# First-chunk schedule of the last interaction-weight pieces, and separation of the tower-weight loads from the hot-id load on the scalar queue

A Trainium2 kernel in raw Bass, reviewed for correctness before it was run.

## The reference

~~~python
import numpy as np
import jax
import jax.numpy as jnp
def _softmax(x, axis=-1):
    return jax.nn.softmax(x, axis=axis)
def _gelu(x):
    return jax.nn.gelu(x, approximate=True)
def _silu(x):
    return jax.nn.silu(x)
def _sigmoid(x):
    return jax.nn.sigmoid(x)
def _layernorm(x, axis=-1, eps=1e-05):
    m = jnp.mean(x, axis=axis, keepdims=True)
    v = jnp.var(x, axis=axis, keepdims=True)
    return (x - m) / jnp.sqrt(v + eps)
def _scatter_add(tgt, idx, src, axis=0):
    return tgt.at[idx].add(src)
def _segment_sum(src, seg, n):
    return jax.ops.segment_sum(src, seg, n)
kernel_name = 'mk_dlrm_tower_d1_rec_r8_61b547'
def setup_inputs(seed: int=0):
    np.random.seed(seed)
    _w = jnp.asarray
    def _rec_inputs():
        import jax
        import jax.numpy as jnp
        _tk = jax.random.key(seed)
        dense_ctx = jax.random.normal(jax.random.fold_in(_tk, 190), (2048, 16), jnp.float32)
        ids = jnp.stack([jax.random.randint(jax.random.fold_in(_tk, 200 + f), (2048,), 0, v, jnp.int32) for f, v in enumerate([12500, 1000, 12500, 12500, 12500, 1000, 1000, 1250, 12500, 12500, 125000, 12500, 125000, 12500, 12500, 1250, 125000, 12500, 1250, 12500, 12500, 125000, 1250, 1250, 125000, 1250, 1250, 1000, 125000, 12500, 1000, 1250, 1000, 12500, 1250, 1250, 12500, 1250, 1000, 12500])], axis=1)
        tbl_0 = 0.05 * jax.random.normal(jax.random.fold_in(_tk, 500 + 0), (12500, 32), jnp.float32)
        tbl_1 = 0.05 * jax.random.normal(jax.random.fold_in(_tk, 500 + 1), (1000, 32), jnp.float32)
        tbl_2 = 0.05 * jax.random.normal(jax.random.fold_in(_tk, 500 + 2), (12500, 32), jnp.float32)
        tbl_3 = 0.05 * jax.random.normal(jax.random.fold_in(_tk, 500 + 3), (12500, 32), jnp.float32)
        tbl_4 = 0.05 * jax.random.normal(jax.random.fold_in(_tk, 500 + 4), (12500, 32), jnp.float32)
        tbl_5 = 0.05 * jax.random.normal(jax.random.fold_in(_tk, 500 + 5), (1000, 32), jnp.float32)
        tbl_6 = 0.05 * jax.random.normal(jax.random.fold_in(_tk, 500 + 6), (1000, 32), jnp.float32)
        tbl_7 = 0.05 * jax.random.normal(jax.random.fold_in(_tk, 500 + 7), (1250, 32), jnp.float32)
        tbl_8 = 0.05 * jax.random.normal(jax.random.fold_in(_tk, 500 + 8), (12500, 32), jnp.float32)
        tbl_9 = 0.05 * jax.random.normal(jax.random.fold_in(_tk, 500 + 9), (12500, 32), jnp.float32)
        tbl_10 = 0.05 * jax.random.normal(jax.random.fold_in(_tk, 500 + 10), (125000, 32), jnp.float32)
        tbl_11 = 0.05 * jax.random.normal(jax.random.fold_in(_tk, 500 + 11), (12500, 32), jnp.float32)
        tbl_12 = 0.05 * jax.random.normal(jax.random.fold_in(_tk, 500 + 12), (125000, 32), jnp.float32)
        tbl_13 = 0.05 * jax.random.normal(jax.random.fold_in(_tk, 500 + 13), (12500, 32), jnp.float32)
        tbl_14 = 0.05 * jax.random.normal(jax.random.fold_in(_tk, 500 + 14), (12500, 32), jnp.float32)
        tbl_15 = 0.05 * jax.random.normal(jax.random.fold_in(_tk, 500 + 15), (1250, 32), jnp.float32)
        tbl_16 = 0.05 * jax.random.normal(jax.random.fold_in(_tk, 500 + 16), (125000, 32), jnp.float32)
        tbl_17 = 0.05 * jax.random.normal(jax.random.fold_in(_tk, 500 + 17), (12500, 32), jnp.float32)
        tbl_18 = 0.05 * jax.random.normal(jax.random.fold_in(_tk, 500 + 18), (1250, 32), jnp.float32)
        tbl_19 = 0.05 * jax.random.normal(jax.random.fold_in(_tk, 500 + 19), (12500, 32), jnp.float32)
        tbl_20 = 0.05 * jax.random.normal(jax.random.fold_in(_tk, 500 + 20), (12500, 32), jnp.float32)
        tbl_21 = 0.05 * jax.random.normal(jax.random.fold_in(_tk, 500 + 21), (125000, 32), jnp.float32)
        tbl_22 = 0.05 * jax.random.normal(jax.random.fold_in(_tk, 500 + 22), (1250, 32), jnp.float32)
        tbl_23 = 0.05 * jax.random.normal(jax.random.fold_in(_tk, 500 + 23), (1250, 32), jnp.float32)
        tbl_24 = 0.05 * jax.random.normal(jax.random.fold_in(_tk, 500 + 24), (125000, 32), jnp.float32)
        tbl_25 = 0.05 * jax.random.normal(jax.random.fold_in(_tk, 500 + 25), (1250, 32), jnp.float32)
        tbl_26 = 0.05 * jax.random.normal(jax.random.fold_in(_tk, 500 + 26), (1250, 32), jnp.float32)
        tbl_27 = 0.05 * jax.random.normal(jax.random.fold_in(_tk, 500 + 27), (1000, 32), jnp.float32)
        tbl_28 = 0.05 * jax.random.normal(jax.random.fold_in(_tk, 500 + 28), (125000, 32), jnp.float32)
        tbl_29 = 0.05 * jax.random.normal(jax.random.fold_in(_tk, 500 + 29), (12500, 32), jnp.float32)
        tbl_30 = 0.05 * jax.random.normal(jax.random.fold_in(_tk, 500 + 30), (1000, 32), jnp.float32)
        tbl_31 = 0.05 * jax.random.normal(jax.random.fold_in(_tk, 500 + 31), (1250, 32), jnp.float32)
        tbl_32 = 0.05 * jax.random.normal(jax.random.fold_in(_tk, 500 + 32), (1000, 32), jnp.float32)
        tbl_33 = 0.05 * jax.random.normal(jax.random.fold_in(_tk, 500 + 33), (12500, 32), jnp.float32)
        tbl_34 = 0.05 * jax.random.normal(jax.random.fold_in(_tk, 500 + 34), (1250, 32), jnp.float32)
        tbl_35 = 0.05 * jax.random.normal(jax.random.fold_in(_tk, 500 + 35), (1250, 32), jnp.float32)
        tbl_36 = 0.05 * jax.random.normal(jax.random.fold_in(_tk, 500 + 36), (12500, 32), jnp.float32)
        tbl_37 = 0.05 * jax.random.normal(jax.random.fold_in(_tk, 500 + 37), (1250, 32), jnp.float32)
        tbl_38 = 0.05 * jax.random.normal(jax.random.fold_in(_tk, 500 + 38), (1000, 32), jnp.float32)
        tbl_39 = 0.05 * jax.random.normal(jax.random.fold_in(_tk, 500 + 39), (12500, 32), jnp.float32)
        _rk = jax.random.fold_in(_tk, 7)
        W_top1 = 0.0354441 * jax.random.normal(jax.random.fold_in(_tk, 801), (796, 512), jnp.float32)
        W_top2 = 0.0441942 * jax.random.normal(jax.random.fold_in(_tk, 802), (512, 256), jnp.float32)
        W_top3 = 0.0625 * jax.random.normal(jax.random.fold_in(_tk, 803), (256, 1), jnp.float32)
        b_top1 = jnp.zeros((512,), jnp.float32)
        b_top2 = jnp.zeros((256,), jnp.float32)
        return (dense_ctx, ids, tbl_0, tbl_1, tbl_2, tbl_3, tbl_4, tbl_5, tbl_6, tbl_7, tbl_8, tbl_9, tbl_10, tbl_11, tbl_12, tbl_13, tbl_14, tbl_15, tbl_16, tbl_17, tbl_18, tbl_19, tbl_20, tbl_21, tbl_22, tbl_23, tbl_24, tbl_25, tbl_26, tbl_27, tbl_28, tbl_29, tbl_30, tbl_31, tbl_32, tbl_33, tbl_34, tbl_35, tbl_36, tbl_37, tbl_38, tbl_39, W_top1, b_top1, W_top2, b_top2, W_top3)
    dense_ctx, ids, tbl_0, tbl_1, tbl_2, tbl_3, tbl_4, tbl_5, tbl_6, tbl_7, tbl_8, tbl_9, tbl_10, tbl_11, tbl_12, tbl_13, tbl_14, tbl_15, tbl_16, tbl_17, tbl_18, tbl_19, tbl_20, tbl_21, tbl_22, tbl_23, tbl_24, tbl_25, tbl_26, tbl_27, tbl_28, tbl_29, tbl_30, tbl_31, tbl_32, tbl_33, tbl_34, tbl_35, tbl_36, tbl_37, tbl_38, tbl_39, W_top1, b_top1, W_top2, b_top2, W_top3 = _rec_inputs()
    def _L0_rec_setup():
        import jax, jax.numpy as jnp
        import numpy as np
        NUM_FIELDS = 40
        _I_IDX, _J_IDX = np.triu_indices(NUM_FIELDS, k=1)
        key = jax.random.key(seed)
        k1, k2 = jax.random.split(key)
        batch, num_fields, embed_dim = (1024, NUM_FIELDS, 32)
        num_interactions = num_fields * (num_fields - 1) // 2
        embeddings = jax.random.normal(k1, (batch, num_fields, embed_dim), dtype=jnp.float32)
        W = jax.random.normal(k2, (num_interactions, embed_dim, embed_dim), dtype=jnp.float32)
        return {'embeddings': embeddings, 'W': W}
    _L0_rec_all = _L0_rec_setup()
    _L0_rec_in = {k: v for k, v in _L0_rec_all.items() if k in ('W',)}
    del _L0_rec_all
    return {'dense_ctx': dense_ctx, 'ids': ids, 'tbl_0': tbl_0, 'tbl_1': tbl_1, 'tbl_2': tbl_2, 'tbl_3': tbl_3, 'tbl_4': tbl_4, 'tbl_5': tbl_5, 'tbl_6': tbl_6, 'tbl_7': tbl_7, 'tbl_8': tbl_8, 'tbl_9': tbl_9, 'tbl_10': tbl_10, 'tbl_11': tbl_11, 'tbl_12': tbl_12, 'tbl_13': tbl_13, 'tbl_14': tbl_14, 'tbl_15': tbl_15, 'tbl_16': tbl_16, 'tbl_17': tbl_17, 'tbl_18': tbl_18, 'tbl_19': tbl_19, 'tbl_20': tbl_20, 'tbl_21': tbl_21, 'tbl_22': tbl_22, 'tbl_23': tbl_23, 'tbl_24': tbl_24, 'tbl_25': tbl_25, 'tbl_26': tbl_26, 'tbl_27': tbl_27, 'tbl_28': tbl_28, 'tbl_29': tbl_29, 'tbl_30': tbl_30, 'tbl_31': tbl_31, 'tbl_32': tbl_32, 'tbl_33': tbl_33, 'tbl_34': tbl_34, 'tbl_35': tbl_35, 'tbl_36': tbl_36, 'tbl_37': tbl_37, 'tbl_38': tbl_38, 'tbl_39': tbl_39, 'W_top1': W_top1, 'b_top1': b_top1, 'W_top2': W_top2, 'b_top2': b_top2, 'W_top3': W_top3, 'L0_rec_W': _L0_rec_in['W']}
def reference(dense_ctx, ids, tbl_0, tbl_1, tbl_2, tbl_3, tbl_4, tbl_5, tbl_6, tbl_7, tbl_8, tbl_9, tbl_10, tbl_11, tbl_12, tbl_13, tbl_14, tbl_15, tbl_16, tbl_17, tbl_18, tbl_19, tbl_20, tbl_21, tbl_22, tbl_23, tbl_24, tbl_25, tbl_26, tbl_27, tbl_28, tbl_29, tbl_30, tbl_31, tbl_32, tbl_33, tbl_34, tbl_35, tbl_36, tbl_37, tbl_38, tbl_39, W_top1, b_top1, W_top2, b_top2, W_top3, L0_rec_W):
    import jax
    import jax.numpy as jnp
    def _L0_rec_ref(embeddings, W):
        import jax, jax.numpy as jnp
        import numpy as np
        NUM_FIELDS = 40
        _I_IDX, _J_IDX = np.triu_indices(NUM_FIELDS, k=1)
        vi = embeddings[:, _I_IDX, :]
        vj = embeddings[:, _J_IDX, :]
        return jnp.einsum('bke,kef,bkf->bk', vi, W, vj)
    e = jnp.stack([tbl_0[ids[:, 0]], tbl_1[ids[:, 1]], tbl_2[ids[:, 2]], tbl_3[ids[:, 3]], tbl_4[ids[:, 4]], tbl_5[ids[:, 5]], tbl_6[ids[:, 6]], tbl_7[ids[:, 7]], tbl_8[ids[:, 8]], tbl_9[ids[:, 9]], tbl_10[ids[:, 10]], tbl_11[ids[:, 11]], tbl_12[ids[:, 12]], tbl_13[ids[:, 13]], tbl_14[ids[:, 14]], tbl_15[ids[:, 15]], tbl_16[ids[:, 16]], tbl_17[ids[:, 17]], tbl_18[ids[:, 18]], tbl_19[ids[:, 19]], tbl_20[ids[:, 20]], tbl_21[ids[:, 21]], tbl_22[ids[:, 22]], tbl_23[ids[:, 23]], tbl_24[ids[:, 24]], tbl_25[ids[:, 25]], tbl_26[ids[:, 26]], tbl_27[ids[:, 27]], tbl_28[ids[:, 28]], tbl_29[ids[:, 29]], tbl_30[ids[:, 30]], tbl_31[ids[:, 31]], tbl_32[ids[:, 32]], tbl_33[ids[:, 33]], tbl_34[ids[:, 34]], tbl_35[ids[:, 35]], tbl_36[ids[:, 36]], tbl_37[ids[:, 37]], tbl_38[ids[:, 38]], tbl_39[ids[:, 39]]], axis=1)
    z = _L0_rec_ref(e, L0_rec_W)
    z = z.reshape(z.shape[0], -1)
    h = jnp.concatenate([z, dense_ctx], axis=1)
    h = jnp.maximum(h @ W_top1 + b_top1, 0.0)
    h = jnp.maximum(h @ W_top2 + b_top2, 0.0)
    y = h @ W_top3
    return y
_drawn_inputs = setup_inputs
def setup_inputs(seed=0):
    import zlib
    import numpy as np
    out = dict(_drawn_inputs(seed))
    spreads = {'b_top1': (0.0, 0.1), 'b_top2': (0.0, 0.1)}
    factors = {}
    for name, (base, spread) in spreads.items():
        noise = np.random.default_rng([zlib.crc32(name.encode()), seed]).standard_normal(out[name].shape)
        drawn = base * np.exp(spread * noise) if base else spread * noise
        out[name] = jnp.asarray(drawn.astype(out[name].dtype))
    for name, factor in factors.items():
        out[name] = (out[name] * factor).astype(out[name].dtype)
    return out
~~~

## The kernel before

This version passed the check below.

~~~python
from contextlib import ExitStack
import numpy as np
import concourse.bass as bass
from concourse import mybir
F32 = mybir.dt.float32
F32R = mybir.dt.float32r
I32 = mybir.dt.int32
BF16 = mybir.dt.bfloat16
F16 = mybir.dt.float16
ALU = mybir.AluOpType
ACT = mybir.ActivationFunctionType
P = 128
FIELDS = 40
E = 32
PER = P // E
GROUPS = FIELDS // PER
NB = 256
TILES = NB // P
HALF = 2
QUADS = 4
UNITS = []
for _c in range(GROUPS):
    _n = PER * (_c + 1) - (1 if _c else 0)
    UNITS += [(_c, list(range(_s, min(_s + 4, _n)))) for _s in range(0, _n, 4)]
_c, _fields = UNITS.pop()
UNITS += [(_c, _fields[:2]), (_c, _fields[2:])]
NU = len(UNITS)
UNIT_END = [sum(1 for c, _ in UNITS if c <= g) for g in range(GROUPS)]
BATCHES = NU // 2
Z_SLOTS = E // PER
Z_BANKS = -(-BATCHES // Z_SLOTS)
T_SLOTS = 2
PROD_SLOTS = 4
HOT = 8
GATHERED = [g for g in range(GROUPS) if g != HOT]
ROW_SLOTS = 9
E_SLOTS = 5
UNIT_START = [0] + UNIT_END[:-1]
LEAD = 8
AHEAD = sum(1 for u in UNIT_START if u < LEAD)
APART = 3
H1_TILES = 4
H2_TILES = 2
assert AHEAD < E_SLOTS and GROUPS % E_SLOTS == 0
assert NU % PROD_SLOTS == 0 and NU % T_SLOTS == 0
assert GROUPS % 2 == 0 and len(GATHERED) * TILES % ROW_SLOTS == 0 and Z_BANKS % 2 == 0
GROUP_TILES = [PER * (c + 1) - (1 if c else 0) for c in range(GROUPS)]
W_TILES = sum(GROUP_TILES)
KB = 2 * Z_BANKS - 1
LAST_BANK = BATCHES - (Z_BANKS - 1) * Z_SLOTS
assert HALF * LAST_BANK == Z_SLOTS
DENSE_AT = [E * q + E - 2 * PER for q in (1, 3)]
DENSE_ROWS = 2 * PER
assert [len(fields) for _, fields in UNITS[-2:]] == [2, 1]
LAYER1_PARTS = [[(half, m) for half in range(2 if zb < Z_BANKS - 1 else 1) for m in range(H1_TILES)]
                for zb in range(Z_BANKS)]
LAYER2_PARTS = [(m, j) for m in range(H2_TILES) for j in range(H1_TILES)]
LAYER1_STEPS = [("layer1", zb, p) for zb in range(Z_BANKS) for p in range(len(LAYER1_PARTS[zb]))]
LAYER1_AT = [29, 30, 31, 33, 34, 35, 36, 38] + [39, 41, 42, 43, 45, 46, 48, 49] + [52, 53, 54, 55]
TAIL = ([("red", BATCHES - 1)] + LAYER1_STEPS[len(LAYER1_AT):]
        + [("layer2", 0, p) for p in range(len(LAYER2_PARTS))] + [("layer3", 0)])
TAIL_AT = [1] + [0, 2, 2, 3, 4, 4, 5, 6] + [9, 9, 10, 11, 12, 12, 13, 14] + [16]
assert len(TAIL) == len(TAIL_AT)
BLOCKS = 8
HOT_SLOTS = 2
TABLE_PARTS = 3
IDS_AT = 15
ONE_HOT_AT = UNIT_START[HOT] - LEAD - BLOCKS - 2
PIECE_TILES = 12
PIECES = -(-W_TILES // PIECE_TILES)
PIECE_SLOTS, LATE_SLOTS = 4, 2
FIRST_PIECES = 9
PIECES_TO_TURN = 3
PIECES_BEFORE = PIECES_TO_TURN * AHEAD
PIECE_AT = [0, 2, 5, 8, 10, 13]
assert len(PIECE_AT) == PIECES - PIECES_BEFORE
def tile_of(c, i):
    return sum(GROUP_TILES[:c]) + i
def steps_of(first, last):
    at = {}
    for g in range(AHEAD, GROUPS):
        unit = UNIT_START[g] - LEAD
        at.setdefault(ONE_HOT_AT if g == HOT - 1 else unit, []).append(("turn", g))
    if not last:
        for g in range(AHEAD):
            at.setdefault(NU - 3 - APART * (AHEAD - 1 - g), []).append(("turn", GROUPS + g))
    steps = []
    for n in range(NU):
        steps += at.get(n, [])
        steps.append(("gen", n))
        if n >= 3 and n % 2:
            b = (n - 3) // 2
            steps.append(("red", b))
        steps += [step for step, unit in zip(LAYER1_STEPS, LAYER1_AT) if unit == n]
        if first and n in PIECE_AT:
            steps.append(("split", PIECES_BEFORE + PIECE_AT.index(n)))
        if n == IDS_AT:
            steps.append(("hot_ids", 0))
        for unit, kind in ((n, "one_hot"), (n - 2, "lookup")):
            block = unit - ONE_HOT_AT
            if 0 <= block < BLOCKS:
                steps.append((kind, block))
        if not first:
            steps += [step for step, unit in zip(TAIL, TAIL_AT) if unit == n]
    return steps
def steps_before():
    steps = []
    for g in range(AHEAD):
        steps += [("split", p) for p in range(PIECES_TO_TURN * g, PIECES_TO_TURN * (g + 1))]
        steps.append(("turn", g))
    for stage in range(2):
        steps.insert(steps.index(("split", 2 * stage + 2)), ("tables", stage))
    return steps
def last_user(n, slots):
    return n - slots + 1
def ends_bank(b):
    return b % Z_SLOTS == Z_SLOTS - 1 or b == BATCHES - 1
def red_parts(b):
    def quadrants(b):
        cuts = [(0, HALF)] if b < BATCHES - LAST_BANK else [(h, 1) for h in range(HALF)]
        slot = b % Z_SLOTS * len(cuts)
        parts = []
        for n, (tile, tiles) in enumerate(cuts):
            for q in range(QUADS):
                u, a = 2 * b + q // 2, q % 2 * HALF + tile
                tiles_left = min(tiles, len(UNITS[u][1]) - a)
                if tiles_left > 0:
                    parts.append((q, slot + n, u, a * NB, tiles_left * NB, slot + n == 0))
        return parts
    rest = range(b + 1, min(BATCHES, (b // Z_SLOTS + 1) * Z_SLOTS))
    order = [part[0] for other in [b, *rest] for part in quadrants(other)]
    return [part + (part[0] not in order[n + 1:],) for n, part in enumerate(quadrants(b))]
def turns_until(g):
    return g // GROUPS * len(GATHERED) + GATHERED.index(g % GROUPS) + 1
def row_slot(g, t):
    return (GATHERED.index(g) * TILES + t) % ROW_SLOTS
def tower_kernel(nc, ids, tables, w_lay, w1_lay, b1, w2, b2, w3, dense_t, ident_in, select_in, hot_ids,
                 hot_tables, row_numbers, out):
    batch = ids.shape[0]
    chunks = batch // NB
    H1, H2 = w2.shape
    M1, M2 = H1 // P, H2 // P
    GATHER = 16 * PER * TILES
    STACK = 16 * QUADS
    assert M1 == H1_TILES and M2 == H2_TILES
    spread = nc.dram_tensor("spread", [GROUPS, P, 2, NB], F32, kind="Internal").ap()
    spread_v = spread.rearrange("s (a e) h b -> s e a h b", e=E)
    hot_ids_16 = nc.dram_tensor("hot_ids_16", [batch // NB, PER * NB], F16, kind="Internal").ap()
    ids_v = ids.rearrange("(k t p) f -> k p t f", t=TILES, p=P)
    out_v = out.rearrange("(k b) o -> k o b", b=NB)
    dense_v = dense_t.rearrange("d (k b) -> k d b", b=NB)
    with ExitStack() as ctx:
        def sb(name, shape, dt=F32):
            return ctx.enter_context(nc.sbuf_tensor(name, shape, dt))
        def ps(name, shape):
            return ctx.enter_context(nc.psum_tensor(name, shape, F32))
        def sem(name):
            return ctx.enter_context(nc.semaphore(name))
        w_stack = sb("w_stack", [P, W_TILES * P], F32R)
        v_stack = sb("v_stack", [P, FIELDS - 1, NB], F32R)
        idx = sb("idx", [P, TILES, FIELDS], I32)
        rows = sb("rows", [P, ROW_SLOTS, P])
        e_t = sb("e_t", [P, E_SLOTS, NB])
        parts = sb("parts", [P, 2, 2, NB], F32R)
        w1_sb = sb("w1_sb", [P, KB, H1])
        w2_sb = sb("w2_sb", [P, M1, H2])
        w3_sb = sb("w3_sb", [P, M2])
        b1_sb = sb("b1_sb", [P, M1])
        b2_sb = sb("b2_sb", [P, M2])
        ident = sb("ident", [P, P])
        select = sb("select", [P, 2 * E - PER])
        tables_16 = sb("tables_16", [P, BLOCKS, TABLE_PARTS, PER, E], BF16)
        row_number = sb("row_number", [P, BLOCKS])
        ids_raw = sb("ids_raw", [P, batch * PER // P], I32)
        ids_half = sb("ids_half", [P, batch * PER // P], F16)
        late = sb("late", [P, PIECE_SLOTS * PIECE_TILES * P])
        w1_flat = w1_sb[:, :, :].rearrange("p k n -> p (k n)")
        assert LATE_SLOTS * PIECE_TILES * P <= w1_flat.shape[1]
        z_at = PROD_SLOTS * 4 * NB
        h1_at = z_at + 2 * HALF * NB
        late_end = h1_at + M1 * NB
        assert late_end <= late.shape[1]
        prod = late[:, 0:z_at].rearrange("p (s n) -> p s n", s=PROD_SLOTS)
        z_sb = late[:, z_at:h1_at].rearrange("p (s b) -> p s b", s=2)
        h1_sb = late[:, h1_at:late_end].rearrange("p (m b) -> p m b", m=M1)
        h2_sb = z_sb[:, 1, :].rearrange("p (m b) -> p m b", m=M2)
        y_sb = z_sb[0:1, 1, 0:NB]
        ids_sb = late[:, h1_at:h1_at + PER * NB // 2].bitcast(F16).rearrange("p (f b) -> p f b", f=PER)
        one_hot = [late[:, h1_at + PER * NB // 2:late_end].bitcast(BF16).rearrange("p (f b) -> p f b", f=PER),
                   z_sb[:, 1, :].bitcast(BF16).rearrange("p (f b) -> p f b", f=PER)]
        tables_raw = w1_sb[:, 0:2, :].rearrange("p k n -> p (k n)").rearrange("p (v f) -> p v f", v=BLOCKS)
        tables_rest = w1_sb[:, 2:4, :].rearrange("p k n -> p (k n)").rearrange("p (v f) -> p v f", v=BLOCKS)
        table_parts = tables_16.rearrange("p v s f e -> p s v (f e)")
        assert PER * E * BLOCKS == 2 * H1 and len(one_hot) == HOT_SLOTS
        t_ps = ps("t_ps", [P, T_SLOTS, 4 * NB])
        z_ps = ps("z_ps", [P, HALF * NB])
        h1_ps = ps("h1_ps", [P, M1, NB])
        h2_ps = h1_ps[:, 0:M2, :]
        y_ps = h1_ps[0:1, M2, :]
        e_ps = ps("e_ps", [P, NB])
        w_loaded = [sem(f"w_loaded{b}") for b in range(PIECE_SLOTS + LATE_SLOTS)]
        w_rounded = sem("w_rounded")
        w_split = sem("w_split")
        selects_loaded = sem("selects_loaded")
        consts = sem("consts")
        hot_loaded = sem("hot_loaded")
        table_copied = sem("table_copied")
        table_subtracted = sem("table_subtracted")
        ids_halved = sem("ids_halved")
        ids_kept = sem("ids_kept")
        hot_ids_loaded = sem("hot_ids_loaded")
        one_hot_made = sem("one_hot_made")
        looked_up = sem("looked_up")
        idx_begun = sem("idx_begun")
        idx_loaded = [sem(f"idx_loaded{c}") for c in range(GROUPS)]
        gathered = [sem(f"gathered{c}") for c in range(GROUPS)]
        group_begun = sem("group_begun")
        turned = sem("turned")
        e_read = sem("e_read")
        split_done = sem("split_done")
        spread_out = [sem(f"spread_out{b}") for b in range(2)]
        loads_begun = sem("loads_begun")
        stacked = [sem(f"stacked{c}") for c in range(GROUPS)]
        gen_done = sem("gen_done")
        mult_done = sem("mult_done")
        red_done = sem("red_done")
        z_read = sem("z_read")
        dense_loaded = sem("dense_loaded")
        layer1_done = sem("layer1_done")
        h1_ready = sem("h1_ready")
        layer2_done = sem("layer2_done")
        h2_ready = sem("h2_ready")
        layer3_done = sem("layer3_done")
        y_ready = sem("y_ready")
        stored = sem("stored")
        CONSTS = 16 * 5
        block = ctx.enter_context(nc.Block())
        def per_chunk(eng, body):
            body(0, steps_of(True, False))
            with eng.Fori(1, chunks - 1) as k:
                body(k, steps_of(False, False))
            body(chunks - 1, steps_of(False, True))
        def piece_of(p):
            start, end = PIECE_TILES * p * P, min(PIECE_TILES * (p + 1), W_TILES) * P
            if p < FIRST_PIECES:
                buffer, slot, use = late, p % PIECE_SLOTS, p // PIECE_SLOTS
                at = slot * PIECE_TILES * P
            else:
                n = p - FIRST_PIECES
                buffer, slot, use = w1_flat, PIECE_SLOTS + n % LATE_SLOTS, n // LATE_SLOTS
                at = n % LATE_SLOTS * PIECE_TILES * P
            return slice(start, end), buffer[:, at:at + end - start], slot, use
        def after(eng, semaphore, count):
            if not (isinstance(count, int) and count <= 0):
                eng.wait_ge(semaphore, count)
        @block.sync
        def _(sp):
            sp.dma_start(idx[:, :, :], ids_v[0]).then_inc(idx_begun, 16)
            def load_w(p):
                cols, raw, slot, use = piece_of(p)
                if use:
                    sp.wait_ge(w_split, p + 1 - (PIECE_SLOTS if p < FIRST_PIECES else LATE_SLOTS))
                elif p >= FIRST_PIECES:
                    sp.wait_ge(table_subtracted, 2)
                for q in range(QUADS):
                    sp.dma_start(raw[E * q:E * q + E], w_lay[:, cols]).then_inc(w_loaded[slot], 16)
            def store(k, g):
                sp.wait_ge(split_done, k * GROUPS + g + 1)
                sp.dma_start(spread[g % GROUPS], parts[:, g % 2, :, :].bitcast(F32)).then_inc(spread_out[g % 2], 16)
            def load(k, c):
                if c < AHEAD:
                    after(sp, gen_done, k * NU - (NU - UNIT_START[GROUPS - 1] - c - 1))
                    sp.sem_inc(loads_begun, 1)
                sp.wait_ge(spread_out[c % 2], (k * (GROUPS // 2) + c // 2 + 1) * 16)
                used = min(PER, FIELDS - 1 - PER * c)
                for q in range(QUADS):
                    sp.dma_start(v_stack[E * q:E * q + E, PER * c:PER * c + used, :].bitcast(F32),
                                 spread_v[c, :, 0:used, q % 2, :]).then_inc(stacked[c], 16)
            def load_idx(k, c):
                sp.wait_ge(gathered[c], (k + 1) * GATHER)
                fs = slice(PER * c, PER * c + PER)
                sp.dma_start(idx[:, :, fs], ids_v[k + 1, :, :, fs]).then_inc(idx_loaded[c], 16)
            def body(k, steps):
                last = ("turn", GROUPS) not in steps
                idx_due = list(range(AHEAD))
                for step in steps:
                    if step[0] == "split" and step[1] + LATE_SLOTS < PIECES:
                        load_w(step[1] + LATE_SLOTS)
                    if step[0] == "turn":
                        g = step[1]
                        store(k, g)
                        load(k + g // GROUPS, g % GROUPS)
                        if g < GROUPS and not last:
                            for c in idx_due[:2] + [g] * (g != HOT):
                                load_idx(k, c)
                            del idx_due[:2]
            for p in range(FIRST_PIECES):
                load_w(p)
            store(0, 0)
            load_w(FIRST_PIECES)
            store(0, 1)
            load_w(FIRST_PIECES + 1)
            load_w(FIRST_PIECES + 2)
            store(0, 2)
            load(0, 0)
            load_w(PIECES_BEFORE)
            load(0, 1)
            store(0, 3)
            load_w(PIECES_BEFORE + 1)
            load(0, 2)
            load(0, 3)
            per_chunk(sp, body)
        @block.gpsimd
        def _(pool):
            def body(k, first):
                waited = None
                for n, c in enumerate(GATHERED):
                    if first:
                        pool.wait_ge(idx_begun, 16)
                    else:
                        pool.wait_ge(idx_loaded[c], k * 16)
                    for t in range(TILES):
                        back = n * TILES + t - ROW_SLOTS
                        held = GATHERED[back // TILES] - (GROUPS if back < 0 else 0)
                        if held != waited and not (first and back < 0):
                            pool.wait_ge(turned, k * len(GATHERED) + turns_until(held))
                            waited = held
                        pool.sem_inc(group_begun, 1)
                        for f in range(PER):
                            pool.indirect_dma_start(
                                out=rows[:, row_slot(c, t), E * f:E * f + E], out_offset=None,
                                in_=tables[PER * c + f],
                                in_offset=bass.IndirectOffsetOnAxis(ap=idx[:, t, PER * c + f:PER * c + f + 1], axis=0),
                            ).then_inc(gathered[c], 16)
            body(0, True)
            with pool.Fori(1, chunks) as k:
                body(k, False)
        @block.scalar
        def _(act):
            act.dma_start(ident[:, :], ident_in).then_inc(selects_loaded, 16)
            act.dma_start(select[:, :], select_in).then_inc(selects_loaded, 16)
            act.dma_start(tables_raw, hot_tables).then_inc(hot_loaded, 16)
            act.dma_start(ids_raw[:, :], hot_ids).then_inc(hot_loaded, 16)
            act.dma_start(row_number[:, :], row_numbers).then_inc(hot_loaded, 16)
            def make_tables(stage):
                if stage == 0:
                    act.wait_ge(hot_loaded, 3 * 16)
                    nc.scalar.copy(table_parts[:, 0], tables_raw).then_inc(table_copied, 1)
                    nc.scalar.copy(ids_half[:, :], ids_raw[:, :]).then_inc(ids_halved, 1)
                    act.wait_ge(ids_halved, 1)
                    act.dma_start(hot_ids_16.rearrange("k n -> (k n)").rearrange("(p n) -> p n", p=P),
                                  ids_half[:, :]).then_inc(ids_kept, 16)
                else:
                    act.wait_ge(table_subtracted, 1)
                    nc.scalar.copy(table_parts[:, 1], tables_rest).then_inc(table_copied, 1)
            def split_w(p):
                cols, raw, slot, use = piece_of(p)
                act.wait_ge(w_loaded[slot], (use + 1) * 16 * QUADS)
                nc.scalar.copy(w_stack[:, cols], raw).then_inc(w_rounded, 1)
            def turn(k, g):
                if g == HOT:
                    act.wait_ge(looked_up, (k + 1) * BLOCKS)
                else:
                    act.wait_ge(turned, k * len(GATHERED) + turns_until(g))
                after(act, spread_out[g % 2], (k * (GROUPS // 2) + g // 2) * 16)
                before = g - E_SLOTS
                after(act, mult_done, k * NU + (UNIT_END[before] if before >= 0 else 0))
                nc.scalar.copy(parts[:, g % 2, 0, :], e_ps[:, 0:NB]).then_inc(e_read, 1)
                nc.scalar.copy(e_t[:, g % E_SLOTS, :], e_ps[:, 0:NB]).then_inc(e_read, 1)
            def read_z(k, zb):
                act.wait_ge(red_done, k * BATCHES + min((zb + 1) * Z_SLOTS, BATCHES))
                after(act, layer1_done, k * Z_BANKS + zb - 1)
                if isinstance(k, int) and k == 0 and zb == 0:
                    act.wait_ge(w_split, FIRST_PIECES)
                if zb == 1:
                    act.wait_ge(looked_up, (k + 1) * BLOCKS)
                    if isinstance(k, int) and k == 0:
                        act.wait_ge(consts, CONSTS)
                used = HALF * NB if zb < Z_BANKS - 1 else NB
                nc.scalar.copy(z_sb[:, zb % 2, 0:used], z_ps[:, 0:used]).then_inc(z_read, 1)
                if zb == Z_BANKS - 1:
                    act.wait_ge(z_read, k * Z_BANKS + zb + 1)
                    for n, at in enumerate(DENSE_AT):
                        act.dma_start(z_sb[at:at + DENSE_ROWS, zb % 2, 0:NB],
                                      dense_v[k, n * DENSE_ROWS:(n + 1) * DENSE_ROWS]).then_inc(dense_loaded, 16)
            def load_hot_ids(k):
                if isinstance(k, int) and k == 0:
                    act.wait_ge(ids_kept, 16)
                    act.wait_ge(w_split, PIECES)
                    act.dma_start(w1_sb[:, :, :], w1_lay).then_inc(consts, 16)
                    act.dma_start(b1_sb[:, :], b1).then_inc(consts, 16)
                    act.dma_start(b2_sb[:, :], b2).then_inc(consts, 16)
                    act.dma_start(w3_sb[:, :], w3).then_inc(consts, 16)
                    act.dma_start(w2_sb[:, :, :], w2.rearrange("(m p) n -> p m n", p=P)).then_inc(consts, 16)
                else:
                    act.wait_ge(layer2_done, k)
                act.dma_start(ids_sb, hot_ids_16[k].unsqueeze(0).broadcast_to([P, PER * NB]).rearrange(
                    "p (f b) -> p f b", f=PER)).then_inc(hot_ids_loaded, 16)
            def tail(k, step):
                if step[0] == "red":
                    read_z(k, Z_BANKS - 1)
                elif step == LAYER1_STEPS[-1]:
                    act.wait_ge(layer1_done, (k + 1) * Z_BANKS)
                    act.wait_ge(looked_up, (k + 1) * BLOCKS)
                    for m in range(M1):
                        nc.scalar.activation(h1_sb[:, m, :], h1_ps[:, m, :], ACT.Relu,
                                             bias=b1_sb[:, m:m + 1]).then_inc(h1_ready, 1)
                elif step[0] == "layer2" and step[2] == len(LAYER2_PARTS) - 1:
                    act.wait_ge(layer2_done, k + 1)
                    for m in range(M2):
                        nc.scalar.activation(h2_sb[:, m, :], h2_ps[:, m, :], ACT.Relu,
                                             bias=b2_sb[:, m:m + 1]).then_inc(h2_ready, 1)
                elif step[0] == "layer3":
                    act.wait_ge(layer3_done, k + 1)
                    nc.scalar.copy(y_sb, y_ps).then_inc(y_ready, 1)
                    act.wait_ge(y_ready, k + 1)
                    act.dma_start(out_v[k], y_sb).then_inc(stored, 16)
            def body(k, steps):
                for step in steps:
                    if step[0] == "turn":
                        turn(k, step[1])
                    elif step[0] == "split":
                        split_w(step[1])
                    elif step[0] == "hot_ids":
                        load_hot_ids(k)
                    elif step in TAIL:
                        tail(k - 1, step)
                    elif step[0] == "red" and ends_bank(step[1]):
                        read_z(k, step[1] // Z_SLOTS)
            for step in steps_before():
                if step[0] == "split":
                    split_w(step[1])
                elif step[0] == "tables":
                    make_tables(step[1])
                else:
                    turn(0, step[1])
            per_chunk(act, body)
            for step in TAIL:
                tail(chunks - 1, step)
            act.wait_ge(stored, chunks * 16)
        @block.vector
        def _(dve):
            def split_w(p):
                cols, raw, _, _ = piece_of(p)
                dve.wait_ge(w_rounded, p + 1)
                nc.vector.tensor_tensor(w_stack[P // 2:P, cols], raw[P // 2:P],
                                        w_stack[P // 2:P, cols].bitcast(F32), ALU.subtract).then_inc(w_split, 1)
            def lower_part(k, g):
                dve.wait_ge(e_read, 2 * (k * GROUPS + g + 1))
                nc.vector.tensor_tensor(parts[:, g % 2, 1, :], e_t[:, g % E_SLOTS, :],
                                        parts[:, g % 2, 0, :].bitcast(F32), ALU.subtract).then_inc(split_done, 1)
            def make_columns(k, n):
                if n == 0:
                    dve.wait_ge(hot_ids_loaded, (k + 1) * 16)
                if n == 1:
                    after(dve, stored, k * 16)
                after(dve, looked_up, k * BLOCKS + n - HOT_SLOTS + 1)
                nc.vector.tensor_scalar(one_hot[n % HOT_SLOTS], ids_sb, row_number[:, n:n + 1], None,
                                        op0=ALU.is_equal).then_inc(one_hot_made, 1)
            def body(k, steps):
                due = []
                for step in steps:
                    if step[0] == "turn":
                        due.append(step)
                    elif step[0] == "split":
                        split_w(step[1])
                    elif step[0] == "one_hot":
                        make_columns(k, step[1])
                    elif step[0] == "gen":
                        n = step[1]
                        c, fields = UNITS[n]
                        cols = len(fields) * NB
                        dve.wait_ge(gen_done, k * NU + n + 1)
                        after(dve, red_done, k * BATCHES + n // 2 - PROD_SLOTS // 2 + 1)
                        nc.vector.tensor_tensor(
                            prod[:, n % PROD_SLOTS, 0:cols].rearrange("p (i b) -> p i b", b=NB),
                            t_ps[:, n % T_SLOTS, 0:cols].rearrange("p (i b) -> p i b", b=NB),
                            e_t[:, c % E_SLOTS, :].unsqueeze(1).broadcast_to([P, len(fields), NB]),
                            ALU.mult).then_inc(mult_done, 1)
                        for turn in due:
                            lower_part(k, turn[1])
                        due.clear()
            def make_tables(stage):
                dve.wait_ge(table_copied, stage + 1)
                if stage == 0:
                    nc.vector.tensor_tensor(tables_rest, tables_raw, table_parts[:, 0],
                                            ALU.subtract).then_inc(table_subtracted, 1)
                else:
                    nc.vector.tensor_tensor(table_parts[:, 2], tables_rest, table_parts[:, 1],
                                            ALU.subtract).then_inc(table_subtracted, 1)
            for step in steps_before():
                if step[0] == "split":
                    split_w(step[1])
                elif step[0] == "tables":
                    make_tables(step[1])
                else:
                    lower_part(0, step[1])
            per_chunk(dve, body)
        @block.tensor
        def _(pe):
            pe.wait_ge(selects_loaded, 2 * 16)
            def turn(k, g):
                pe.wait_ge(gathered[g % GROUPS], (k + 1 + g // GROUPS) * GATHER)
                after(pe, e_read, 2 * (k * GROUPS + g))
                for t in range(TILES):
                    mm = nc.tensor.transpose(e_ps[:, t * P:(t + 1) * P], rows[:, row_slot(g % GROUPS, t), :], ident[:, :])
                mm.then_inc(turned, 1)
            def look_up(k, n):
                if n == 0:
                    pe.wait_ge(e_read, 2 * (k * GROUPS + HOT))
                pe.wait_ge(one_hot_made, k * BLOCKS + n + 1)
                for part in range(TABLE_PARTS):
                    for f in range(PER):
                        mm = nc.tensor.matmul(e_ps[E * f:E * f + E, :], tables_16[:, n, part, f, :],
                                              one_hot[n % HOT_SLOTS][:, f, :],
                                              start=(n == 0 and part == 0),
                                              stop=(n == BLOCKS - 1 and part == TABLE_PARTS - 1))
                mm.then_inc(looked_up, 1)
            def gen(k, n):
                c, fields = UNITS[n]
                if n == UNIT_START[c]:
                    pe.wait_ge(stacked[c], (k + 1) * STACK)
                    if isinstance(k, int) and k == 0:
                        pe.wait_ge(w_split, max(FIRST_PIECES, -(-tile_of(c + 1, 0) // PIECE_TILES)))
                after(pe, mult_done, k * NU + last_user(n, T_SLOTS))
                for a, i in enumerate(fields):
                    at = tile_of(c, i) * P
                    mm = nc.tensor.matmul(t_ps[:, n % T_SLOTS, a * NB:(a + 1) * NB], w_stack[:, at:at + P],
                                          v_stack[:, i, :], start=True, stop=True)
                mm.then_inc(gen_done, 1)
            def red(k, b):
                if b % Z_SLOTS == 0:
                    after(pe, z_read, k * Z_BANKS + b // Z_SLOTS)
                pe.wait_ge(mult_done, k * NU + 2 * b + 2)
                for q, s, u, at, cols, opens, closes in red_parts(b):
                    mm = nc.tensor.matmul(z_ps[E * q:E * q + E, 0:cols],
                                          select[:, E - PER - PER * s:2 * E - PER - PER * s],
                                          prod[:, u % PROD_SLOTS, at:at + cols],
                                          start=opens, stop=closes)
                mm.then_inc(red_done, 1)
            def layer1(k, zb, part):
                half, m = LAYER1_PARTS[zb][part]
                if zb == 0 and part == 0:
                    after(pe, y_ready, k)
                if isinstance(k, int) and k == 0 and zb == 0 and part == 0:
                    pe.wait_ge(consts, CONSTS)
                if part == 0:
                    pe.wait_ge(z_read, k * Z_BANKS + zb + 1)
                kb = 2 * zb + half
                if kb == KB - 1 and m == 0:
                    pe.wait_ge(dense_loaded, (k + 1) * 16 * len(DENSE_AT))
                mm = nc.tensor.matmul(h1_ps[:, m, :], w1_sb[:, kb, m * P:(m + 1) * P],
                                      z_sb[:, zb % 2, half * NB:(half + 1) * NB],
                                      start=(kb == 0 and m % 2 == 0), stop=(kb == KB - 1),
                                      skip_group_check=True)
                if part == len(LAYER1_PARTS[zb]) - 1:
                    mm.then_inc(layer1_done, 1)
            def tail(k, step):
                if step[0] == "red":
                    red(k, step[1])
                elif step[0] == "layer1":
                    layer1(k, step[1], step[2])
                elif step[0] == "layer2":
                    m, j = LAYER2_PARTS[step[2]]
                    if step[2] == 0:
                        pe.wait_ge(h1_ready, (k + 1) * M1)
                    mm = nc.tensor.matmul(h2_ps[:, m, :],
                                          w2_sb[:, j, m * P:(m + 1) * P], h1_sb[:, j, :],
                                          start=(m == 0 and j == 0), stop=(j == M1 - 1), skip_group_check=True)
                    if step[2] == len(LAYER2_PARTS) - 1:
                        mm.then_inc(layer2_done, 1)
                else:
                    pe.wait_ge(h2_ready, (k + 1) * M2)
                    for j in range(M2):
                        mm = nc.tensor.matmul(y_ps, w3_sb[:, j:j + 1], h2_sb[:, j, :],
                                              start=(j == 0), stop=(j == M2 - 1))
                    mm.then_inc(layer3_done, 1)
            def body(k, steps):
                for step in steps:
                    if step[0] == "turn":
                        if step[1] != HOT:
                            turn(k, step[1])
                    elif step[0] == "lookup":
                        look_up(k, step[1])
                    elif step[0] == "gen":
                        gen(k, step[1])
                    elif step in TAIL:
                        tail(k - 1, step)
                    elif step[0] == "red":
                        red(k, step[1])
                    elif step[0] == "layer1":
                        layer1(k, step[1], step[2])
            for g in range(AHEAD):
                turn(0, g)
            per_chunk(pe, body)
            for step in TAIL:
                tail(chunks - 1, step)
def kernel(**inputs):
    import concourse.bacc as bacc
    from concourse.bass_utils import run_bass_kernel_spmd
    nc = bacc.Bacc("TRN2", target_bir_lowering=False, num_devices=1)
    arrays = {}
    def give(name, a):
        a = np.ascontiguousarray(a)
        arrays[name] = a
        return nc.dram_tensor(name, a.shape, mybir.dt.from_np(a.dtype), kind="ExternalInput").ap()
    def pair(i, j):
        return i * FIELDS - i * (i + 1) // 2 + j - i - 1
    def columns(name):
        return np.asarray(inputs[name]).reshape(-1, P).T
    table_rows = [inputs[f"tbl_{f}"].shape[0] for f in range(FIELDS)]
    hot = sorted(sorted(range(FIELDS), key=lambda f: table_rows[f])[:PER])
    order = [f for f in range(FIELDS) if f not in hot]
    order[PER * HOT:PER * HOT] = hot
    assert max(table_rows[f] for f in hot) <= BLOCKS * P
    w = np.asarray(inputs["L0_rec_W"])
    w_lay = np.zeros((E, W_TILES, PER, E), w.dtype)
    w_top1 = np.asarray(inputs["W_top1"])
    w1_lay = np.zeros((P, KB, w_top1.shape[1]), w_top1.dtype)
    for n, (c, fields) in enumerate(UNITS):
        for a, i in enumerate(fields):
            batch, q, half = n // 2, 2 * (n % 2) + a // HALF, a % HALF
            zb, slot = batch // Z_SLOTS, batch % Z_SLOTS
            if zb == Z_BANKS - 1:
                slot, half = 2 * slot + half, 0
            for jj in range(PER):
                j = PER * c + jj
                if j > i:
                    first, second = sorted((order[i], order[j]))
                    w_pair = w[pair(first, second)]
                    w_lay[:, tile_of(c, i), jj, :] = w_pair if first == order[i] else w_pair.T
                    w1_lay[E * q + PER * slot + jj, 2 * zb + half] = w_top1[pair(first, second)]
    pairs = w.shape[0]
    for n, at in enumerate(DENSE_AT):
        w1_lay[at:at + DENSE_ROWS, -1] = w_top1[pairs + n * DENSE_ROWS:pairs + (n + 1) * DENSE_ROWS]
    select = np.zeros((P, 2 * E - PER), np.float32)
    select[np.arange(P), E - PER + np.arange(P) // E] = 1.0
    ids_all = np.asarray(inputs["ids"])[:, order]
    hot_tables = np.zeros((P, BLOCKS, PER, E), np.asarray(inputs["tbl_0"]).dtype)
    for n, f in enumerate(hot):
        table = np.zeros((BLOCKS * P, E), hot_tables.dtype)
        table[:table_rows[f]] = np.asarray(inputs[f"tbl_{f}"])
        hot_tables[:, :, n, :] = table.reshape(BLOCKS, P, E).transpose(1, 0, 2)
    hot_ids = ids_all[:, PER * HOT:PER * HOT + PER].reshape(-1, NB, PER).transpose(0, 2, 1).reshape(P, -1)
    row_numbers = (np.arange(BLOCKS)[None, :] * P + np.arange(P)[:, None]).astype(np.float32)
    ids = give("ids", ids_all)
    tables = [None if f in hot else give(f"tbl_{f}", inputs[f"tbl_{f}"]) for f in order]
    args = [
        give("w_lay", w_lay.reshape(E, -1)), give("w1_lay", w1_lay), give("b1_lay", columns("b_top1")),
        give("W_top2", inputs["W_top2"]), give("b2_lay", columns("b_top2")), give("w3_lay", columns("W_top3")),
        give("dense_t", np.asarray(inputs["dense_ctx"]).T), give("ident_lay", np.eye(P, dtype=np.float32)),
        give("select_lay", select), give("hot_ids", hot_ids),
        give("hot_tables", hot_tables.reshape(P, BLOCKS, PER * E)), give("row_numbers", row_numbers),
    ]
    batch = inputs["ids"].shape[0]
    out = nc.dram_tensor("y", (batch, 1), F32, kind="ExternalOutput").ap()
    tower_kernel(nc, ids, tables, *args, out)
    r = run_bass_kernel_spmd(nc, [arrays], core_ids=[0])
    return r.results[0]["y"]
~~~

## The change

The last six of the eighteen interaction-weight pieces are rounded and split three units apart in the first chunk, at units 2 to 17, so that less of this work falls on the opening units. The tower weights in `w1_sb` reuse the staging buffer of those pieces, so the loads of the tower weights and biases become a step of their own, two units after the last split. The hot-id broadcast stays at unit 15 and no longer waits for every split, because it writes a part of `late` that was finished with much earlier. Later chunks keep their schedule.

~~~diff
--- before.py
+++ after.py
@@ -71,9 +71,9 @@
 PIECE_SLOTS, LATE_SLOTS = 4, 2
 FIRST_PIECES = 9
 PIECES_TO_TURN = 3
 PIECES_BEFORE = PIECES_TO_TURN * AHEAD
-PIECE_AT = [0, 2, 5, 8, 10, 13]
+PIECE_AT = [2, 5, 8, 11, 14, 17]
 assert len(PIECE_AT) == PIECES - PIECES_BEFORE
 def tile_of(c, i):
     return sum(GROUP_TILES[:c]) + i
 def steps_of(first, last):
@@ -93,8 +93,10 @@
             steps.append(("red", b))
         steps += [step for step, unit in zip(LAYER1_STEPS, LAYER1_AT) if unit == n]
         if first and n in PIECE_AT:
             steps.append(("split", PIECES_BEFORE + PIECE_AT.index(n)))
+        if first and n == PIECE_AT[-1] + 2:
+            steps.append(("weights", 0))
         if n == IDS_AT:
             steps.append(("hot_ids", 0))
         for unit, kind in ((n, "one_hot"), (n - 2, "lookup")):
             block = unit - ONE_HOT_AT
@@ -382,17 +384,18 @@
                     act.wait_ge(z_read, k * Z_BANKS + zb + 1)
                     for n, at in enumerate(DENSE_AT):
                         act.dma_start(z_sb[at:at + DENSE_ROWS, zb % 2, 0:NB],
                                       dense_v[k, n * DENSE_ROWS:(n + 1) * DENSE_ROWS]).then_inc(dense_loaded, 16)
+            def load_weights():
+                act.wait_ge(w_split, PIECES)
+                act.dma_start(w1_sb[:, :, :], w1_lay).then_inc(consts, 16)
+                act.dma_start(b1_sb[:, :], b1).then_inc(consts, 16)
+                act.dma_start(b2_sb[:, :], b2).then_inc(consts, 16)
+                act.dma_start(w3_sb[:, :], w3).then_inc(consts, 16)
+                act.dma_start(w2_sb[:, :, :], w2.rearrange("(m p) n -> p m n", p=P)).then_inc(consts, 16)
             def load_hot_ids(k):
                 if isinstance(k, int) and k == 0:
                     act.wait_ge(ids_kept, 16)
-                    act.wait_ge(w_split, PIECES)
-                    act.dma_start(w1_sb[:, :, :], w1_lay).then_inc(consts, 16)
-                    act.dma_start(b1_sb[:, :], b1).then_inc(consts, 16)
-                    act.dma_start(b2_sb[:, :], b2).then_inc(consts, 16)
-                    act.dma_start(w3_sb[:, :], w3).then_inc(consts, 16)
-                    act.dma_start(w2_sb[:, :, :], w2.rearrange("(m p) n -> p m n", p=P)).then_inc(consts, 16)
                 else:
                     act.wait_ge(layer2_done, k)
                 act.dma_start(ids_sb, hot_ids_16[k].unsqueeze(0).broadcast_to([P, PER * NB]).rearrange(
                     "p (f b) -> p f b", f=PER)).then_inc(hot_ids_loaded, 16)
@@ -420,8 +423,10 @@
                     if step[0] == "turn":
                         turn(k, step[1])
                     elif step[0] == "split":
                         split_w(step[1])
+                    elif step[0] == "weights":
+                        load_weights()
                     elif step[0] == "hot_ids":
                         load_hot_ids(k)
                     elif step in TAIL:
                         tail(k - 1, step)
~~~

## The check

The check is the build for the chip, then a run in the instruction-level simulator with its race detector on. The run must end, and the outputs must be finite and agree with the reference within bounds. The ways it can end:

A. it passes
B. a data race: two accesses to the same memory (SBUF, PSUM or DRAM) that nothing orders, a PSUM bank conflict among them
C. a semaphore race: a wait that different increments can meet, or an increment or clear that is not ordered with a wait and can change what the wait sees
D. deadlock or hang: instructions wait on each other for ever, whether the build finds the cycle, the simulator stops, or the run times out
E. NaN or inf turns up in an output or on the way
F. wrong values: finite, but they differ from the reference by more than the check allows
G. a read of memory that was never written or still holds another tile's data, or an access out of bounds
H. the build refuses the kernel: no space, an operand or instruction that the hardware rules do not allow, or a check of the builder such as low-precision accumulation
I. the chip stops the program with an error

## The review, before the run

Constants: `UNIT_START` is 0, 1, 3, 6, 10, 15, 21, 28, 36, 45. There are 56 units, 211 weight tiles and 18 pieces. Pieces 12 to 17 now split at units 2, 5, 8, 11, 14, 17. The new step comes at unit 19, in the first chunk only.

**Least trusted place: the hot-id load without `act.wait_ge(w_split, PIECES)`.** `h1_at` is 4096 + 1024 = 5120, so `ids_sb` is columns 5120–5631 of `late`. That is inside slot 3 (4608–6143), which pieces 3 and 7 used. The DMA must follow ACT's copy and DVE's subtract of piece 7, so it needs `w_split` ≥ 8. The explicit wait for `FIRST_PIECES` in `read_z(0, 0)` comes only at unit 17, after the load at unit 15, so it does not help.

Another chain does. ACT's `turn(0, 5)` at unit 7 waits `mult_done` ≥ `UNIT_END[0]` = 1. That product waited for `gen_done` ≥ 1, and PE's `gen(0, 0)` waited `w_split` ≥ `max(FIRST_PIECES, ...)` = 9. Each `w_split` increment follows `w_rounded`, so ACT's copy is covered too. A second chain exists: `load_w(11)` waited `w_split` ≥ 10, and ACT waited for that load before copying piece 11. The staging DMAs of pieces 3 and 7 were waited for through `w_loaded`. The source `hot_ids_16` is ordered by `ids_kept`.

**Tower weights into `w1_sb`.** Pieces 9–17 occupy 3072 of the 3584 columns. `load_weights` waits `w_split` ≥ 18, so the reads on both engines are over. The hot tables in the same buffer were finished before `load_w(9)`, which waited `table_subtracted` ≥ 2. Readers: PE waits `consts` ≥ 80 at unit 29, the first of `LAYER1_AT`. ACT waits the same in `read_z(0, 1)` at unit 33, before any bias is used. Five DMAs of 16 give exactly 80.

**Staging reuse.** SP issues `load_w(14)` to `load_w(17)` at units 2, 5, 8, 11. Each waits for the split of piece p − 2, the earlier holder of its slot. Pieces 12 and 13 are loaded before the body. Their splits wait (use + 1) × 64 on a slot semaphore that has only one use in flight.

**Deadlock.**
- SP at unit 2 now does store 4, load 4 and the id reloads before `load_w(14)`. Piece 14 is needed only at unit 8, so nothing before it depends on that load.
- `load_w(17)` at unit 11 needs split 15. That split needs `load_w(15)` from unit 5 and the product of unit 11. `gen(10)` needs `stacked[4]`, which SP issued at unit 2.
- At unit 17 ACT does `read_z(0, 0)` before copying piece 17. That needs `red_done` ≥ 8, and PE's eighth reduction needs `mult_done` ≥ 16. DVE has both finished before it blocks on `w_rounded` ≥ 18.
- At unit 19 ACT waits for split 17, which DVE issues at unit 17 and which waits on nothing later in ACT's stream.

**PE against `w_stack`.** Group 6 at unit 21 needs 9 splits, group 7 at unit 28 needs 12, group 8 at 36 needs 15, and group 9 at 45 needs 18. All are explicit waits and all come after unit 17.

**Other users of slot 3.** `one_hot` is written by DVE from unit 18, after its own reads and its wait on `hot_ids_loaded`. `z_sb[:, 1]` and `h1_sb` are still gated by `looked_up`.

**Step dispatch.** The tuple `("weights", 0)` matches only ACT's new branch. SP, DVE and PE fall through, and it is not in `TAIL`. The assertion on `PIECE_AT` holds: 6 = 18 − 12. The Fori body and the last chunk do not contain the step.

**Build, PSUM, numerics.** There are no new operands, shapes, banks or arithmetic. The DMAs are the same ones, issued in another order.

Chances: A 94, B 2.5, C 0.5, D 1.5, E 0.2, F 0.5, G 0.4, H 0.3, I 0.1.

Forecast: A

## The result

The version passed the check.

## Which parts matter

Each of these was run through the same check:

- the change without its part at lines 75 to 75 (from `PIECE_AT = [0, 2, 5, 8, 10, 13]`) of the kernel before: passed the check
- the change without its part at lines 389 to 394 (from `act.wait_ge(w_split, PIECES)`) of the kernel before: deadlocked ("DeadlockException: Deadlock detected! / simulate(): machine quiescent with 6 timeline(s) still parked — deadlock: /   core 0 I-1118: parked on SemWait { wait: SyncWait { sync_type: semaphore, id: 107, ant_name: Some("w_split"), wait_mode: sem_ge_imm, wait_value: Some(18), wait_reg: None }, receive_overhead_ns: 4 }")

## Why

The riskiest place is the hot-id DMA into `ids_sb` at unit 15, which lost `act.wait_ge(w_split, PIECES)`. `h1_at` is 5120, so the DMA writes columns 5120 to 5631 of `late`. Those lie in staging slot 3 (4608 to 6143), which held pieces 3 and 7. The write needs `w_split` ≥ 8, and no wait in `load_hot_ids` says so any more.

Other lines give that order on the same ACT queue, before unit 15:

- `load_w(11)` runs `sp.wait_ge(w_split, p + 1 - ...)`, which is 10. ACT waits for that load in `act.wait_ge(w_loaded[slot], ...)` before it copies piece 11, ahead of the body.
- `turn(0, 5)` at unit 7 waits `mult_done` ≥ 1. That product needs `gen(0, 0)`, which runs `pe.wait_ge(w_split, max(FIRST_PIECES, ...))`, or 9.

DVE raises `w_split` only after `dve.wait_ge(w_rounded, p + 1)`, so ACT's copy of piece 7 is covered as well as DVE's read.

The old wait could not stay where it was. By unit 14 pieces 12 to 16 have been split, so `w_split` can reach 17 at most. In ACT's code order the hot-id step is at unit 15 and the copy of piece 17 is at unit 17. With the old wait kept, ACT waits at unit 15 for 18. DVE can raise that count only after ACT's own later copy of piece 17 raises `w_rounded`.

The run without the part at lines 389 to 394 ended this way, with a timeline parked on `w_split` at 18. Only one of its six parked timelines is printed. PE also waits for 18, but at unit 45, and DVE would be held at unit 17 long before that, so ACT fits best. That run also contained the weight loads twice, but with ACT held at that wait it stopped before either set.

The run without the schedule part passed. With the old `PIECE_AT` the last split is at unit 13 and the new step falls at unit 15, just before the hot-id step. ACT then still waits for 18 before the hot-id load, so this run does not exercise the dropped wait. Only the full version's pass does.

The weight loads are safe because `load_weights` opens with `act.wait_ge(w_split, PIECES)` at unit 19, after piece 17's split at unit 17. Pieces 9 to 17 stage in `w1_flat`. Without that wait, the DMA into `w1_sb` could overwrite piece 17 while DVE still subtracts it (not run). Piece 16 is covered otherwise: `read_z(0, 0)` at unit 17 implies `mult_done` ≥ 16, and DVE issues that product after the subtract of piece 16.

On the reading side, five DMAs raise `consts` by 80 in all. PE waits for `CONSTS` at unit 29 and ACT in `read_z` at `zb == 1`, unit 33. Had the load step been placed after unit 33 in ACT's order, ACT would have waited for loads it had not yet issued (not run).

At unit 17 ACT does `read_z(0, 0)` before copying piece 17. It needs `red_done` ≥ 8, and the eighth reduction needs `mult_done` ≥ 16. DVE has made those products before it blocks on `w_rounded` ≥ 18, so the units' order leaves no cycle.

The evidence does not settle which of the two chains the race detector relied on. It also does not say whether the new spacing saves time.

## On a chip

The check shown is a build and a simulator run, so nothing shown covers a run on a chip or its speed. The Trainium skill's page "DMA: Bandwidth & Descriptors" says that only the full count of a completion semaphore means that all the data has landed; the code waits for the full 80 on `consts` and a full 16 on `hot_ids_loaded`, so that point does not rest on simulator timing.

## The review in hindsight

The review was right. The deciding step was that it did not accept the missing wait at unit 15 on the strength of a later one. It placed `ids_sb` in slot 3, derived the need for `w_split` ≥ 8, and rejected the `FIRST_PIECES` wait in `read_z(0, 0)` because that comes at unit 17. It then found two chains on ACT that already imply 9 and 10.

It also ordered `load_weights` at unit 19 after split 17 at unit 17, which is the comparison that the run with the old block left in turns into a deadlock. It did not say that the old wait at unit 15 would have blocked ACT ahead of its own copy of piece 17, so the move was required and not only convenient. That is an omission and did not affect the forecast.

## What to carry to other kernels

When work is moved later in an engine's stream, find every wait on that engine for the count the work feeds. A wait left ahead of the engine's own contribution deadlocks if its count cannot be reached without that contribution, as the run with the old wait at unit 15 did. When a wait is dropped, work out the smallest count that each access it guarded really needs, and find an earlier wait on the same engine that already implies it.
